# Paged grouped-query attention block with routed expert and adapter layers

A Trainium2 kernel in raw Bass, and a series of changes to it. Each change is traced through the code, then its result is given.

A first stage walks 32 pairs of sequences: it forms the residual rows and the queries, keys and values, rotates and normalises the queries and keys on the vector, scalar and pool engines, and stores all of these to scratch memory in HBM. A second stage gathers old and new key and value rows with indirect DMAs, computes masked softmax attention per pair, and runs the output, expert and adapter layers one and two pairs behind. Its tensors, made by `sbt` inside `with pb:`, are allocated after the first-stage tensors of `with pa:` have been released. All engines run one block without a barrier between the stages, so semaphores alone order them. `first_stage_done` waits for four first-stage counts: `s_qt` at 32, `s_wl` at 5, and `s_x1o` and `s_kvo` at 512.

## The inputs

The reference program's inputs, by name, type and shape:

~~~text
x: float32 [64, 64, 512]
itok_B_1_198: int32 [64]
itok_Bx257_0_4111: int32 [64, 257]
itok_B_37_3939: int32 [64]
itok_B_0_15: int32 [64]
itok_B_0_6: int32 [64]
L0_cond_weights: float32 [200, 64, 64]
L1_cond_Wq: float32 [512, 512]
L1_cond_Wk: float32 [256, 512]
L1_cond_Wv: float32 [256, 512]
L1_cond_Wo: float32 [512, 512]
L1_cond_q_norm_scale: float32 [64]
L1_cond_k_norm_scale: float32 [64]
L1_cond_k_blocks: float32 [4112, 4, 16, 64]
L1_cond_v_blocks: float32 [4112, 4, 16, 64]
L2_cond_W: float32 [16, 512, 512]
L2_cond_b: float32 [16, 512]
L3_cond_W: float32 [512, 512]
L3_cond_A: float32 [8, 16, 512]
L3_cond_Bm: float32 [8, 512, 16]
L3_cond_scalings: float32 [8]
~~~

## The kernel

This version passes the check below. Parts that the changes do not touch are left out, as marked.

~~~python
from contextlib import ExitStack
import concourse.bass as bass
from concourse import mybir
F32 = mybir.dt.float32
I32 = mybir.dt.int32
F32R = mybir.dt.float32r
BF16 = mybir.dt.bfloat16
ALU = mybir.AluOpType
ACT = mybir.ActivationFunctionType
AXX = mybir.AxisListType.X
NB, T, D = 64, 64, 512
PAIRS = NB // 2
P = 128
KC = D // P
H, G, HD = 8, 4, 64
GP = G // 2
BLOCK, NBLK, NPOOL = 16, 257, 4112
WINDOW = 256
SCALE = 256.0 ** -0.5
EPS = 1e-6
SLOTS = 21
SPAN = SLOTS * BLOCK
CH = SPAN // 3
NCH = 3
WSLOTS = 5
NW = NB * WSLOTS
SLOT_MAX = NBLK - SLOTS
RUNS, WRUNS = NBLK - SLOTS + 1, NBLK - WSLOTS + 1
MSPLIT = 512 // (2 * BLOCK)
A_MAX = (NBLK * BLOCK - T) - BLOCK * SLOT_MAX
MASKW = SPAN + A_MAX
BIG = float(1 << 17)
NEG = -1e30
KVW = 2 * G * HD
E, NA, RANK, S0 = 16, 8, 16, 200
BD_CLEARED = 3
IDENT_MADE = 5
N_CONST = 19
SPLACE = NB * SLOTS // 3
SPER = SLOTS // 3
SHIFTW = CH + (SPER - 1) * BLOCK
EARLY = 8
PI = 3.141592653589793
C1, C2 = 6.28125, 0.0019353071795864769
MAGIC = 12582912.0
class Pair:
    def __init__(self, i, par):
        self.i, self.par, self.n = i, par, i * 2 + par
    def move(self, by):
        return Pair(self.i + (self.par + by) // 2, (self.par + by) % 2)
def at(tile, per_tile, i):
    return tile * per_tile + (i + 1)
def wait(eng, sem, value):
    if isinstance(value, int) and value <= 0:
        return
    eng.wait_ge(sem, value)
def wait_all(eng, passed, *pairs):
    for sem, value in pairs:
        wait(eng, sem, value)
    eng.sem_inc(passed, 1)
def exact_products(mm, out, pairs, start, stop):
# ... lines 62 to 65 left out
def build(nc, t, out):
    ctx = ExitStack()
    with ctx:
        def sb(name, shape, dt=F32):
            return ctx.enter_context(nc.sbuf_tensor(name, shape, dt))
        def sem(name):
            return ctx.enter_context(nc.semaphore(name))
        bank = [ctx.enter_context(nc.psum_tensor(f"bank{i}", [P, 512], F32)) for i in range(8)]
        x1_d = nc.dram_tensor("x1_scratch", [PAIRS, P, D], F32).ap()
        qt_d = nc.dram_tensor("qt_scratch", [PAIRS, P, D], F32).ap()
        kv_d = nc.dram_tensor("kv_scratch", [NB * T, KVW], F32).ap()
        tab_d = nc.dram_tensor("tab_scratch", [NB, SLOTS], F32).ap()
        tabw_d = nc.dram_tensor("tabw_scratch", [NB, WSLOTS], F32).ap()
# ... lines 79 to 92 left out
        KVE = sb("KVE", [CH, 2 * NCH * KVW])
        idxs_e = sb("idxs_e", [CH, 2, 2 * NCH], I32)
        QT = sb("QT", [P, 2, KC, T])
# ... lines 96 to 98 left out
        NWL = KC * D * 2 + KC * P + D
        wlh = sb("wlh", [P, NWL], F32R)
        wll = sb("wll", [P, NWL], F32R)
        def late(tile, which):
            a, n = {"wo": (0, D), "w3": (KC * D, D), "a": (2 * KC * D, P), "b": (2 * KC * D + KC * P, D)}[which]
            k = 1 if which == "b" else KC
            return tile[:, a:a + k * n].rearrange("p (k n) -> p k n", k=k)
# ... lines 106 to 159 left out
        with pa:
            def sa(name, shape, dt=F32):
                return pa.enter_context(nc.sbuf_tensor(name, shape, dt))
# ... lines 163 to 167 left out
            X = sa("X", [P, D])
            X1 = sa("X1", [P, D])
            XTH = sa("XTH", [P, KC, P], F32R)
            XTL = sa("XTL", [P, KC, P], F32R)
            QK = sa("QK", [P, H + G, HD])
            SQ = sa("SQ", [P, H + G, HD])
            RT = sa("RT", [P, H + G, HD])
            SW = sa("SW", [P, H + G, HD])
            KVR = sa("KVR", [P, KVW])
            QR = sa("QR", [P, H, HD])
# ... lines 178 to 240 left out
            N_SMALL = 6
            block = ctx.enter_context(nc.Block())
            def bodies(eng, body, between={}):
                cuts = sorted({1, PAIRS - 3, PAIRS - 2, PAIRS - 1, PAIRS} | set(between))
                begin = 0
                for cut in cuts:
                    if cut + 1 - begin <= 2:
                        for p in range(begin, cut + 1):
                            body(p)
                    else:
                        with eng.Fori(begin, cut + 1) as p:
                            body(p)
                    begin = cut + 1
                    if cut in between:
                        between[cut]()
            def has_pair(q):
                return not isinstance(q, int) or 0 <= q < PAIRS
# ... lines 258 to 262 left out
            RTL, SWL = (X1[:, i * G * HD:(i + 1) * G * HD].rearrange("p (g d) -> p g d", g=G) for i in range(2))
            def is_last(p):
                return isinstance(p, int) and p == PAIRS - 1
            PREP = {}
            @block.vector
            def _(dve):
# ... lines 269 to 278 left out
                def both(ins_of):
                    for k, turn in (0, 0.0), (1, 0.25):
                        n[0] += 1
                        ins_of(k, turn).then_inc(s_prep, 1)
                    dve.wait_ge(s_prep, n[0])
                def angles(a, b):
# ... lines 285 to 410 left out
                def first(q):
                    dve.wait_ge(s_xin, at(q, 16, 15))
                    dve.wait_ge(s_l0, at(q, 1, 0))
                    wait(dve, s_x1o, 16 * q)
                    wait(dve, s_xtp, q)
                    v.tensor_tensor(X1[:, :], bank[0][:, :], X[:, :], ALU.add).then_inc(s_x1, 1)
# ... lines 417 to 421 left out
                R = 5
# ... lines 423 to 429 left out
                def keys_then_queries(p):
                    hh, done = HD // 2, R * p
                    dve.wait_ge(s_kve, p + 1)
                    dve.wait_ge(s_x1o, 16 * PAIRS)
                    dve.wait_ge(s_xtp, PAIRS)
                    for dst, tab in (RTL, tab1), (SWL, tab2):
# ... lines 436 to 468 left out
                def body(p):
                    if is_last(p):
                        return keys_then_queries(p)
                    if has_pair(p):
                        dve.wait_ge(s_qe, at(p, 1, 0))
                        wait(dve, s_sum, p)
                        rotated(p, 0, H, 0, 2)
                        wait(dve, s_qr, p)
                        rotated(p, 0, H, 0, 1)
                    if has_pair(p + 1) and not (isinstance(p, int) and p == 0):
                        turned(p + 1)
                    if not has_pair(p):
                        return
                    dve.wait_ge(s_kve, at(p, 1, 0))
                    rotated(p, H, H + G, 1, 1)
                    rotated(p, H, H + G, 1, 2)
                    v.tensor_reduce(ss[:, :], SQ[:, :, :], AXX, ALU.add).then_inc(s_rope, 1)
                    dve.wait_ge(s_rope, at(p, R, R - 1))
                    v.tensor_scalar(var[:, :], ss[:, :], 1.0 / HD, EPS, ALU.mult, ALU.add).then_inc(s_var, 1)
                    if has_pair(p + 2):
                        first(p + 2)
                    dve.wait_ge(s_sd, at(p, 1, 0))
                    v.reciprocal(ri[:, :], sd[:, :]).then_inc(s_ri, 1)
# ... lines 492 to 524 left out
                def late_low(i):
                    def run():
                        dve.wait_ge(s_wlh, i + 1)
                        part = slice(i * 1024, (i + 1) * 1024)
                        split(wlh[:, part], wll[:, part], wlr[:, part]).then_inc(s_wl, 1)
                    return run
                between = {p: go_on(1, rest) for p in (0, 1, 2, 4)}
# ... lines 532 to 543 left out
            def _(sp):
# ... lines 545 to 571 left out
                sp.dma_start(X[:, :], x_v[1]).then_inc(s_xin, 16)
                sp.dma_start(x1_d[0], X1[:, :]).then_inc(s_x1o, 16)
                def store_qt(q):
                    sp.wait_ge(s_qt, at(q, 1, 0))
                    sp.dma_start(qt_d[bass.ds(q, 1)], QT[:, :, :, :].rearrange("p b c t -> p (b c t)")
                                 ).then_inc(s_qto, 16)
                def body(p):
                    if has_pair(p + 2):
                        blocks(p + 2)
                    if has_pair(p + 1):
                        sp.wait_ge(s_x1, at(p + 1, 1, 0))
                        sp.dma_start(x1_d[bass.ds(p + 1, 1)], X1[:, :]).then_inc(s_x1o, 16)
                    if has_pair(p + 2):
                        sp.dma_start(X[:, :], x_v[bass.ds(p + 2, 1)]).then_inc(s_xin, 16)
                    if has_pair(p - 2) and not is_last(p - 1):
                        store_qt(p - 2)
                    if has_pair(p - 1):
                        if is_last(p - 1):
                            sp.wait_ge(s_krl, 1)
                        else:
                            sp.wait_ge(s_kr, at(p - 1, 1, 0))
                        sp.wait_ge(s_ve, at(p - 1, 1, 0))
                        rows = X if is_last(p - 1) else KVR
                        sp.dma_start(kvd_v[bass.ds(p - 1, 1)], rows[:, :]).then_inc(s_kvo, 16)
                    if is_last(p - 1):
                        store_qt(p - 2)
# ... lines 598 to 629 left out
                store_qt(PAIRS - 1)
                sp.wait_ge(s_x1o, 16 * PAIRS)
                sp.wait_ge(s_kvo, 16 * PAIRS)
            @block.gpsimd
            def _(pool):
                made = [0]
                def make(ins):
                    made[0] += 1
                    ins.then_inc(s_const, 1)
                    pool.wait_ge(s_const, made[0])
                def counting(tile, step, base, up):
                    make(nc.gpsimd.iota(tile, pattern=[[step, tile.shape[1]]], base=base, channel_multiplier=up))
# ... lines 642 to 667 left out
                def body(p):
                    if not has_pair(p) or is_last(p):
                        return
                    hh = HD // 2
                    g = nc.gpsimd
                    pool.wait_ge(s_rope, at(p, 5, 3))
                    g.tensor_tensor(RT[:, :, 0:hh], RT[:, :, 0:hh], SW[:, :, hh:HD], ALU.add).then_inc(s_rsum, 1)
                    pool.wait_ge(s_rsum, at(p, 1, 0))
                    g.tensor_tensor(RT[:, :, hh:HD], RT[:, :, hh:HD], SW[:, :, 0:hh], ALU.add).then_inc(s_sum, 1)
                    pool.wait_ge(s_sum, at(p, 1, 0))
                    pool.wait_ge(s_ri, at(p, 1, 0))
                    wait(pool, s_kvo, 16 * p)
                    g.tensor_tensor(KVR[:, 0:G * HD].rearrange("p (g d) -> p g d", g=G), RT[:, H:H + G, :],
                                    ri[:, H:H + G].unsqueeze(2).to_broadcast([P, G, HD]),
                                    ALU.mult).then_inc(s_kr, 1)
                    wait(pool, s_qtp, p)
                    g.tensor_tensor(QR[:, :, :], RT[:, 0:H, :], ri[:, 0:H].unsqueeze(2).to_broadcast([P, H, HD]),
                                    ALU.mult).then_inc(s_qr, 1)
                def pages():
                    pool.wait_ge(s_prep, PREP["rows"])
                    for out_, table, rows, runs in ((tabi21, "tab21", row21, RUNS), (tabi5, "tab5", row5, WRUNS)):
                        pool.indirect_dma_start(
                            out=out_[:, :], out_offset=None, in_=t[table],
                            in_offset=bass.IndirectOffsetOnAxis(ap=rows[:, 0:1], axis=0),
                            bounds_check=NB * runs - 1, oob_is_err=False).then_inc(s_tabg, 16)
                def first_rows(b, c):
                    def run():
                        if c == 0:
                            pool.wait_ge(s_idx, 1)
                            nc.gpsimd.tensor_copy(idxs_e[:, b, :], idxT[:, :, b:b + 1].rearrange("p a o -> p (a o)")
                                                  ).then_inc(s_reg_e[b], 1)
                            pool.wait_ge(s_reg_e[b], 1)
                        a = (b * NCH + c) * KVW
                        pool.indirect_dma_start(
                            out=KVE[:, a:a + KVW], out_offset=None, in_=t["pool"],
                            in_offset=bass.IndirectOffsetOnAxis(ap=idxs_e[:, b, c:c + 1], axis=0),
                            bounds_check=NPOOL * BLOCK - 1, oob_is_err=False).then_inc(s_old_e[b][c], 16)
                    return run
                early = {25: first_rows(0, 0), 26: in_turn(first_rows(0, 1), first_rows(0, 2))}
                early.update({27 + c: first_rows(1, c) for c in range(NCH)})
                bodies(pool, body, {9: pages} | early)
                pool.wait_ge(s_kvo, 16 * PAIRS)
                for c in range(NCH):
                    pool.wait_ge(s_old_e[0][c], 16)
                    pool.indirect_dma_start(
                        out=KVE[:, c * KVW:(c + 1) * KVW], out_offset=None, in_=kv_d,
                        in_offset=bass.IndirectOffsetOnAxis(ap=idxs_e[:, 0, NCH + c:NCH + c + 1], axis=0),
                        bounds_check=NB * T - 1, oob_is_err=False).then_inc(s_new_e[0], 16)
            @block.scalar
            def _(act):
                def copy(dst, src):
                    return nc.scalar.activation(dst, src, ACT.Copy)
# ... lines 720 to 728 left out
                turned(0)
                def sines(turn, a, b):
                    act.wait_ge(s_arg, turn)
                    nc.scalar.activation(trk[:, :, a:b], tr[:, :, a:b], ACT.Sin).then_inc(s_sin, 1)
                sines(1, 0, EARLY)
# ... lines 734 to 741 left out
                def keys_then_queries(p):
# ... lines 743 to 756 left out
                    copy(QT[:, :, :, :].rearrange("p b c t -> p c b t"),
                         bank[4][:, :].rearrange("p (c b t) -> p c b t", c=KC, b=2)).then_inc(s_qt, 1)
                    act.wait_ge(s_var, p + 2)
                    nc.scalar.activation(sd[:, 0:H], var[:, 0:H], ACT.Sqrt).then_inc(s_sd, 1)
                def body(p):
                    if is_last(p):
                        return keys_then_queries(p)
                    if has_pair(p):
                        act.wait_ge(s_qps, at(p, 1, 0))
                        wait(act, s_rope, 5 * p)
                        copy(QK[:, 0:H, :], bq)
                        nc.scalar.activation(SQ[:, 0:H, :], bq, ACT.Square).then_inc(s_qe, 1)
                        act.wait_ge(s_kvps, at(p, 1, 0))
                        copy(QK[:, H:H + G, :], bk)
                        nc.scalar.activation(SQ[:, H:H + G, :], bk, ACT.Square).then_inc(s_kve, 1)
                    if has_pair(p + 1):
                        turned(p + 1)
                    if has_pair(p - 1):
                        wait(act, s_qto, 16 * (p - 1))
                        act.wait_ge(s_qtp, at(p - 1, 1, 0))
                        copy(QT[:, :, :, :].rearrange("p b c t -> p c b t"),
                             bank[4][:, :].rearrange("p (c b t) -> p c b t", c=KC, b=2)).then_inc(s_qt, 1)
                    if has_pair(p):
                        act.wait_ge(s_var, at(p, 1, 0))
                        nc.scalar.activation(sd[:, :], var[:, :], ACT.Sqrt).then_inc(s_sd, 1)
                        wait(act, s_kvo, 16 * p)
                        copy(KVR[:, G * HD:KVW], bank[3][:, G * HD:KVW]).then_inc(s_ve, 1)
                bodies(act, body, {6: lambda: sines(2, EARLY, PAIRS)} |
                       {26: in_turn(late_high(0), late_high(1))} | {p: late_high(p - 25) for p in (27, 28, 29)})
            @block.tensor
            def _(pe):
# ... lines 788 to 835 left out
                def body(p):
                    if has_pair(p):
                        pe.wait_ge(s_xt, at(p, 1, 0))
                        if is_last(p):
                            keys_and_values(p)
                        wait(pe, s_qe, p)
                        for k in range(KC):
                            if isinstance(p, int) and p == 0:
                                pe.wait_ge(s_wq, k + 1)
                            last = exact_products(mm, bank[2][:, :], [(XTH[:, k, :], XTL[:, k, :], wqh[:, k, 0:512],
                                                                       wql[:, k, 0:512])], k == 0, k == KC - 1)
                        last.then_inc(s_qps, 1)
                        if isinstance(p, int) and p in middle:
                            middle[p]()
                        if not is_last(p):
                            keys_and_values(p)
                    if has_pair(p + 1):
                        xt(p + 1)
                    if has_pair(p + 2):
                        l0(p + 2)
                    if has_pair(p - 1):
                        pe.wait_ge(s_qr, at(p - 1, 1, 0))
                        wait(pe, s_qt, p - 1)
                        for c in range(KC):
                            last = nc.tensor.transpose(bank[4][:, c * P:(c + 1) * P],
                                                       QR[:, 2 * c:2 * c + 2, :].rearrange("p a b -> p (a b)"),
                                                       ident[:, :])
                        last.then_inc(s_qtp, 1)
# ... lines 864 to 874 left out
        with pb:
            def sbt(name, shape, dt=F32):
                return pb.enter_context(nc.sbuf_tensor(name, shape, dt))
            KV = [KVE[:, i * NCH * KVW:(i + 1) * NCH * KVW].rearrange("p (c f) -> p c f", c=NCH) for i in range(2)]
            KV += [sbt(f"KV{i}", [CH, NCH, KVW]) for i in range(2, 4)]
            idxs = [idxs_e[:, i, :] for i in range(2)] + [sbt(f"idxs{i}", [CH, 2 * NCH], I32) for i in range(2, 4)]
            FM = FM_e + [sbt(f"FM{i}", [P, SPAN]) for i in range(2, 4)]
            QB = [QB0, sbt("QB1", [P, 2, KC, T])]
            KT = [sbt(f"KT{i}", [P, GP, SPAN]) for i in range(2)]
            SM = [sbt(f"SM{i}", [P, SPAN]) for i in range(2)]
            PR = [sbt(f"PR{i}", [P, SPAN]) for i in range(2)]
            PT = [sbt(f"PT{i}", [CH, NCH, P]) for i in range(2)]
            OTH = sbt("OTH", [P, KC, 2, T], F32R)
            OTL = sbt("OTL", [P, KC, 2, T], F32R)
# ... lines 889 to 896 left out
            BB = sbt("BB", [P, D])
            XBB = sbt("XBB", [P, D])
            XO = sbt("XO", [P, D])
# ... lines 900 to 902 left out
            XAM = sbt("XAM", [P, 2, T])
            XAH = sbt("XAH", [P, P], F32R)
            XAL = sbt("XAL", [P, P], F32R)
# ... lines 906 to 928 left out
            s_x2p = sem("x2_turned")
            s_xt2 = sem("x2t_ready")
            s_bb = sem("bias_rows_in")
            s_xbb = sem("bias_added")
            s_l2 = sem("l2_done")
            s_x3 = sem("x3_ready")
            s_x3p = sem("x3_turned")
            s_xt3h = sem("x3t_high")
            s_xt3 = sem("x3t_ready")
            s_xa = sem("xa_done")
            s_xam = sem("xa_masked")
            s_xah = sem("xa_high")
            s_xal = sem("xa_split")
            s_l3 = sem("l3_done")
            s_xo = sem("out_ready")
            def first_stage_done(eng):
                eng.wait_ge(s_qt, PAIRS)
                eng.wait_ge(s_wl, 5)
                eng.wait_ge(s_x1o, 16 * PAIRS)
                eng.wait_ge(s_kvo, 16 * PAIRS)
            def bodies(eng, body):
                for n in range(4):
                    body(Pair(n // 2, n % 2), True, n >= 1, n >= 2)
                with eng.Fori(2, PAIRS // 2 - 1) as i:
                    body(Pair(i, 0), True, True, True)
                    body(Pair(i, 1), True, True, True)
                for n in range(PAIRS - 2, PAIRS + 2):
                    body(Pair(n // 2, n % 2), n < PAIRS, n <= PAIRS, True)
            def last_dense(p):
                return isinstance(p, int) and p == PAIRS
            def last_pair(pr):
                return isinstance(pr.n, int) and pr.n == PAIRS - 1
            @block.gpsimd
            def _(pool):
                def places(pr, b):
                    k, n = 2 * pr.par + b, pr.n * 2 + b
                    wait_all(pool, s_pass_pool, (s_new[k], 16 * NCH * pr.i))
                    nc.gpsimd.tensor_copy(idxs[k][:, :], idxT[:, :, bass.ds(n, 1)].rearrange("p a o -> p (a o)")
                                          ).then_inc(s_reg[k], 1)
                def body(pr, attention, dense, adapted):
                    if not attention:
                        return
                    p = pr.n
                    def used(b):
                        return 8 * (p - 2) + 4 * (b + 1)
                    def held(b):
                        k = 2 * pr.par + b
                        wait_all(pool, s_pass_pool, (s_pv, used(b)), (s_reg[k], at(pr.i, 1, 0)))
                        for c in range(NCH):
                            pool.indirect_dma_start(
                                out=KV[k][:, c, :], out_offset=None, in_=t["pool"],
                                in_offset=bass.IndirectOffsetOnAxis(ap=idxs[k][:, c:c + 1], axis=0),
                                bounds_check=NPOOL * BLOCK - 1, oob_is_err=False).then_inc(s_old[k][c], 16)
                    def fresh(b):
                        k = 2 * pr.par + b
                        for c in range(NCH):
                            wait_all(pool, s_pass_pool, (s_old[k][c], at(pr.i, 16, 15)))
                            pool.indirect_dma_start(
                                out=KV[k][:, c, :], out_offset=None, in_=kv_d,
                                in_offset=bass.IndirectOffsetOnAxis(ap=idxs[k][:, NCH + c:NCH + c + 1], axis=0),
                                bounds_check=NB * T - 1, oob_is_err=False).then_inc(s_new[k], 16)
                    first = isinstance(p, int) and p == 0
                    if not first:
                        held(0)
                        places(pr, 1)
                        fresh(0)
                        held(1)
                    else:
                        fresh(1)
                        first_stage_done(pool)
                    if not last_pair(pr):
                        places(pr.move(1), 0)
                    if not first:
                        fresh(1)
                bodies(pool, body)
            @block.sync
            def _(sp):
                first_stage_done(sp)
                def queries(pr):
                    wait(sp, s_s, 8 * (pr.n - 1))
                    sp.dma_start(QB[pr.par][:, :, :, :].rearrange("p b c t -> p (b c t)"),
                                 qt_d[bass.ds(pr.n, 1)]).then_inc(s_qin[pr.par], 16)
                def store(q):
                    sp.wait_ge(s_xo, at(q, 1, 0))
                    sp.dma_start(out_v[bass.ds(q, 1)], XO[:, :]).then_inc(s_ost, 16)
                def windows(pr):
                    for b in range(2):
                        k, n = 2 * pr.par + b, pr.n * 2 + b
                        m0 = sp.value_load(moff[0:1, bass.ds(n, 1)], min_val=0, max_val=A_MAX)
                        wait(sp, s_mx, 8 * (pr.n - 2) + 4 * (b + 1))
                        sp.dma_start(FM[k][:, :], mask[:, bass.ds(m0, SPAN)]).then_inc(s_fm[k], 16)
                def body(pr, attention, dense, adapted):
                    p = pr.n
                    def landed(b):
                        ahead = pr.move(1 + b)
                        if not (isinstance(p, int) and ahead.n >= PAIRS):
                            for c in range(NCH):
                                wait(sp, s_old[2 * ahead.par + 1 - b][c], at(ahead.i, 16, 15))
                    def weights(b):
                        e = sp.value_load(eid[0:1, bass.ds(p * 2 + b, 1)], min_val=0, max_val=E - 1)
                        wait(sp, s_l2, p - 1)
                        landed(b)
                        sp.dma_start(W2[pr.par][b][:, :], w2_v[bass.ds(e, 1)]).then_inc(s_w2in[pr.par][b], 16)
                    def bias_rows():
                        numbers = [sp.value_load(eid[0:1, bass.ds(p * 2 + b, 1)], min_val=0, max_val=E - 1)
                                   for b in range(2)]
                        wait(sp, s_xbb, p)
                        for b, e in enumerate(numbers):
                            sp.dma_start(BB[b * T:(b + 1) * T, :], b2_v[bass.ds(e, 1)]).then_inc(s_bb, 16)
                    if isinstance(p, int) and p == 0:
                        sp.wait_ge(s_new[1], 16 * NCH)
                    if isinstance(p, int) and p == 0:
                        sp.wait_ge(s_qto, 16 * PAIRS)
                    if attention and not last_pair(pr):
                        queries(pr.move(1))
                        windows(pr.move(1))
                    if isinstance(p, int) and p == 0:
                        sp.wait_ge(s_new[3], 16 * NCH)
                    if attention:
                        weights(0)
                    if adapted:
                        store(p - 2)
                    if not attention:
                        return
                    wait(sp, s_x2, p)
                    sp.dma_start(XB1[:, :], x1_d[bass.ds(p, 1)]).then_inc(s_x1in, 16)
                    bias_rows()
                    weights(1)
                bodies(sp, body)
                sp.wait_ge(s_ost, 16 * PAIRS)
            @block.scalar
            def _(act):
                first_stage_done(act)
                def copy(dst, src):
                    return nc.scalar.activation(dst, src, ACT.Copy)
                def keys(pr, b, gp):
                    act.wait_ge(s_ktp, at(pr.n, 4, 2 * b + gp))
                    copy(KT[b][:, gp, :], bank[4][:, 0:SPAN]).then_inc(s_kt, 1)
                def exp(p, u):
                    act.wait_ge(s_m, at(p, 8, u))
                    wait(act, s_ptp, p * 8 + u - 1)
                    nc.scalar.activation(PR[u % 2][:, :], SM[u % 2][:, :], ACT.Exp, bias=nb[:, u:u + 1],
                                         scale=SCALE, accum_out=rs[:, u:u + 1]).then_inc(s_e, 1)
                def probs(p, u):
                    act.wait_ge(s_ptp, at(p, 8, u))
                    wait(act, s_pv, p * 8 + u - 1)
                    copy(PT[u % 2][:, :, :].rearrange("p c t -> p (c t)"),
                         bank[2 + u % 2][0:CH, 0:NCH * P]).then_inc(s_pt, 1)
                def heads(p, b):
                    act.wait_ge(s_pv, at(p, 8, 4 * b + 3))
                    wait(act, s_o, p)
                    copy(OTH[:, :, b, :], bank[5][:, 0:256].rearrange("p (c t) -> p c t", c=KC)).then_inc(s_oth, 1)
                def body(pr, attention, dense, adapted):
                    p, q, r = pr.n, pr.n - 1, pr.n - 2
                    if adapted:
                        act.wait_ge(s_x3p, at(r, 1, 0))
                        copy(XTH3[:, :, :].rearrange("p k t -> p (k t)"), bank[7][:, :]).then_inc(s_xt3h, 1)
                    if dense:
                        probs(q, 6)
                        probs(q, 7)
                    if attention:
                        keys(pr, 0, 1)
                        exp(p, 0)
                        exp(p, 1)
                    if dense:
                        heads(q, 1)
                    if attention:
                        probs(p, 0)
                        probs(p, 1)
                        keys(pr, 1, 0)
                        exp(p, 2)
                        exp(p, 3)
                    if dense:
                        act.wait_ge(s_x2p, at(q, 1, 0))
                        copy(XT2[:, :, :, :].rearrange("p k b t -> p (k b t)"), bank[7][:, :]).then_inc(s_xt2, 1)
                    if attention:
                        probs(p, 2)
                        probs(p, 3)
                        keys(pr, 1, 1)
                        exp(p, 4)
                        exp(p, 5)
                        heads(p, 0)
                        probs(p, 4)
                        probs(p, 5)
                        if not last_pair(pr):
                            keys(pr.move(1), 0, 0)
                        exp(p, 6)
                        exp(p, 7)
                keys(Pair(0, 0), 0, 0)
                bodies(act, body)
            @block.vector
            def _(dve):
                first_stage_done(dve)
                v = nc.vector
                def low(dst, exact, high):
                    return v.tensor_tensor(dst, exact, high.bitcast(F32), ALU.subtract)
                def masked(pr, u):
                    p, k = pr.n, 2 * pr.par + u // 4
                    wait_all(dve, s_pass_dve, (s_fm[k], at(pr.i, 16, 15)), (s_e, p * 8 + u - 1), (s_s, at(p, 8, u)))
                    v.tensor_tensor_reduce(out=SM[u % 2][:, :], in0=bank[u % 2][:, 0:SPAN], in1=FM[k][:, :],
                                           scale=1.0, scalar=-3e38, op0=ALU.add, op1=ALU.max,
                                           accum_out=mx[:, u:u + 1]).then_inc(s_mx, 1)
                    dve.wait_ge(s_mx, at(p, 8, u))
                    v.tensor_scalar(nb[:, u:u + 1], mx[:, u:u + 1], -SCALE, None, ALU.mult).then_inc(s_m, 1)
                def norm(p, j):
                    dve.wait_ge(s_e, at(p, 8, 2 * j + 1))
                    v.reciprocal(rinv[:, 2 * j:2 * j + 2], rs[:, 2 * j:2 * j + 2]).then_inc(s_rinv, 1)
                    dve.wait_ge(s_rinv, at(p, 4, j))
# ... lines 1137 to 1146 left out
                def out_sum(r, of):
# ... lines 1148 to 1150 left out
                    v.tensor_tensor(XO[:, :], bank[of][:, :], XB3[:, :], ALU.add).then_inc(s_xo, 1)
                def body(pr, attention, dense, adapted):
                    p, q, r = pr.n, pr.n - 1, pr.n - 2
                    if attention:
# ... lines 1155 to 1194 left out
                        v.tensor_tensor(XBB[:, :], XB2[:, :], BB[:, :], ALU.add).then_inc(s_xbb, 1)
                    if last_dense(p):
                        out_sum(r, 0)
                        dve.wait_ge(s_xo, r + 1)
                    if attention:
                        masked(pr, 6)
                        masked(pr, 7)
                    if dense:
                        dve.wait_ge(s_xbb, at(q, 1, 0))
                        x3(q)
                    if attention:
                        norm(p, 3)
                bodies(dve, body)
            @block.tensor
            def _(pe):
                first_stage_done(pe)
                mm = nc.tensor.matmul
                wo_h, wo_l, w3_h, w3_l = late(wlh, "wo"), late(wll, "wo"), late(wlh, "w3"), late(wll, "w3")
                a_h, a_l, b_h, b_l = late(wlh, "a"), late(wll, "a"), late(wlh, "b"), late(wll, "b")
                def turn_x(tile, s_done):
                    for k in range(KC):
                        last = nc.tensor.transpose(bank[7][:, k * P:(k + 1) * P], tile[:, k * P:(k + 1) * P],
                                                   ident[:, :])
                    last.then_inc(s_done, 1)
                def keys(pr, b, gp):
                    k = 2 * pr.par + b
                    wait(pe, s_kt, 4 * pr.n + 2 * b + gp)
                    if gp == 0:
                        pe.wait_ge(s_new[k], at(pr.i, 16 * NCH, 16 * NCH - 1))
                    for c in range(NCH):
                        last = nc.tensor.transpose(bank[4][:, c * CH:(c + 1) * CH],
                                                   KV[k][:, c, gp * P:(gp + 1) * P], ident[0:CH, 0:CH])
                    last.then_inc(s_ktp, 1)
                def scores(pr, j):
                    p, b, gp = pr.n, j // 2, j % 2
                    if j == 0:
                        pe.wait_ge(s_qin[pr.par], at(pr.i, 16, 15))
                    pe.wait_ge(s_kt, at(p, 4, j))
                    wait(pe, s_mx, p * 8 + 2 * j)
                    for g2 in range(2):
                        rows = slice(g2 * HD, (g2 + 1) * HD)
                        mm(bank[g2][:, 0:SPAN],
                           QB[pr.par][rows, b, 2 * gp:2 * gp + 2, :].rearrange("p c t -> p (c t)"),
                           KT[b][rows, gp, :], start=True, stop=True).then_inc(s_s, 1)
                def turn(p, u):
                    pe.wait_ge(s_pn, at(p, 8, u))
                    wait(pe, s_pt, p * 8 + u - 1)
                    for c in range(NCH):
                        last = nc.tensor.transpose(bank[2 + u % 2][0:CH, c * P:(c + 1) * P],
                                                   PR[u % 2][:, c * CH:(c + 1) * CH], ident[:, :])
                    last.then_inc(s_ptp, 1)
                def values(pr, j):
                    p, b, gp = pr.n, j // 2, j % 2
                    pe.wait_ge(s_pt, at(p, 8, 2 * j + 1))
                    if gp == 0:
                        wait(pe, s_ot, 2 * p + b)
                    for c in range(NCH):
                        for g2 in range(2):
                            g = 2 * gp + g2
                            last = mm(bank[5][g2 * HD:(g2 + 1) * HD, gp * P:(gp + 1) * P],
                                      KV[2 * pr.par + b][:, c, (G + g) * HD:(G + g + 1) * HD], PT[g2][:, c, :],
                                      start=(c == 0), stop=(c == NCH - 1))
                            if c == NCH - 1:
                                last.then_inc(s_pv, 1)
                def output(q, a, b):
                    if a == 0:
                        pe.wait_ge(s_ot, at(q, 2, 1))
                    tok = [x[:, :, :, :].rearrange("p c b t -> p c (b t)") for x in (OTH, OTL)]
                    last = exact_products(mm, bank[7][:, :], [(tok[0][:, c, :], tok[1][:, c, :], wo_h[:, c, :],
                                                               wo_l[:, c, :]) for c in range(a, b)], a == 0, b == KC)
                    if b == KC:
                        last.then_inc(s_o, 1)
                def expert(pr, a, b):
                    if a == 0:
                        pe.wait_ge(s_xt2, at(pr.n, 1, 0))
                        wait(pe, s_xo, pr.n - 1)
                    for k in range(a, b):
                        for half in range(2):
                            if k == 0:
                                pe.wait_ge(s_w2in[pr.par][half], at(pr.i, 16, 15))
                            last = mm(bank[6][half * T:(half + 1) * T, :], XT2[:, k, half, :],
                                      W2[pr.par][half][:, k * D:(k + 1) * D], start=(k == 0), stop=(k == KC - 1),
                                      skip_group_check=True)
                    if b == KC:
                        last.then_inc(s_l2, 1)
# ... lines 1280 to 1284 left out
                def adapted_sum(r, of):
                    pe.wait_ge(s_xal, at(r, 1, 0))
                    exact_products(mm, bank[of][:, :], [(XAH[:, :], XAL[:, :], b_h[:, 0, :], b_l[:, 0, :])],
                                   False, True).then_inc(s_l3, 1)
                def busy(n):
                    for _ in range(n):
                        mm(bank[2][:, 0:P], ident[:, :], ident[:, :], start=True, stop=True)
                def last_output(before):
# ... lines 1293 to 1306 left out
                    busy(4)
                def dense3(a, b, start, of=6):
                    exact_products(mm, bank[of][:, :], [(*x3t[k], w3_h[:, k, :], w3_l[:, k, :]) for k in range(a, b)],
                                   start, False)
                def dense3_high(r):
                    pe.wait_ge(s_xt3h, at(r, 1, 0))
                    for k in range(KC):
                        for w in (w3_h, w3_l):
                            mm(bank[6][:, :], XTH3[:, k, :], w[:, k, :], start=k == 0 and w is w3_h, stop=False)
                def dense3_low():
                    for k in range(KC):
                        mm(bank[6][:, :], XTL3[:, k, :], w3_h[:, k, :], start=False, stop=False)
                def body(pr, attention, dense, adapted):
# ... lines 1320 to 1325 left out
                    if adapted:
                        pe.wait_ge(s_x3, at(r, 1, 0))
                        turn_x(XB3, s_x3p)
                    if not attention:
                        busy(6)
                    if dense:
                        turn(q, 6)
                        turn(q, 7)
                    if attention:
                        keys(pr, 0, 1)
                    if adapted:
                        dense3_high(r)
                        adapter(r, 7)
                    if dense:
                        values(before, 3)
                    if attention:
                        scores(pr, 1)
                        turn(p, 0)
                        turn(p, 1)
                        keys(pr, 1, 0)
                    if adapted:
                        dense3_low()
                        adapted_sum(r, 6)
                    if dense:
                        if adapted:
                            pe.wait_ge(s_xam, at(r, 1, 0))
                        output(q, 0, KC)
                    if attention:
                        values(pr, 0)
                    if attention:
                        scores(pr, 2)
                    if dense:
                        pe.wait_ge(s_x2, at(q, 1, 0))
                        turn_x(XB2, s_x2p)
                    if attention:
                        turn(p, 2)
                        turn(p, 3)
                        keys(pr, 1, 1)
                    if dense:
                        expert(before, 0, 2)
                    if attention:
                        values(pr, 1)
                    if attention:
                        scores(pr, 3)
                        turn(p, 4)
                        turn(p, 5)
                    if more:
                        keys(pr.move(1), 0, 0)
                    if dense:
                        expert(before, 2, KC)
                    if attention:
                        values(pr, 2)
                keys(Pair(0, 0), 0, 0)
                bodies(pe, body)
def kernel(**inputs):
    import numpy as np
    import concourse.bacc as bacc
    from concourse.bass_utils import run_bass_kernel_spmd
    a = {k: np.asarray(v) for k, v in inputs.items()}
    cond, tab, kv = a["itok_B_1_198"], a["itok_Bx257_0_4111"], a["itok_B_37_3939"]
    ident, adapter = a["itok_B_0_15"], a["itok_B_0_6"]
    order = [4 * gp + 2 * g2 + j for gp in range(GP) for j in range(2) for g2 in range(2)]
    wq = a["L1_cond_Wq"].reshape(H, HD, D)[order].reshape(H * HD, D)
    wo = a["L1_cond_Wo"].reshape(D, H, HD)[:, order].reshape(D, H * HD)
    def rows(pool):
        return pool.transpose(0, 2, 1, 3).reshape(NPOOL * BLOCK, G * HD)
    half = HD // 2
    arrays = {
        "x": a["x"].reshape(NB * T, D),
# ... lines 1395 to 1417 left out
    t = {k: nc.dram_tensor(f"in_{k}", v.shape, mybir.dt.from_np(v.dtype), kind="ExternalInput").ap()
         for k, v in arrays.items()}
    out = nc.dram_tensor("out_dram", (NB * T, D), F32, kind="ExternalOutput").ap()
# ... lines 1421 to 1424 left out
~~~

## The check

Each version is built for the chip and then run in the instruction-level simulator with its race detector on. The run must end, and the outputs must be finite and agree with the reference within bounds. A version can fail by a data race (a PSUM bank conflict among them), a semaphore race, a deadlock, NaN or inf, wrong values, a read of memory that it has not written, or a refusal by the build. The simulator fills memory that was never written with NaN and refuses most reads of bytes that still belong to an earlier tile.

## Change 1, to the kernel above

~~~diff
--- before.py
+++ after.py
@@ -960,6 +960,7 @@
                 return isinstance(pr.n, int) and pr.n == PAIRS - 1
             @block.gpsimd
             def _(pool):
+                first_stage_done(pool)
                 def places(pr, b):
                     k, n = 2 * pr.par + b, pr.n * 2 + b
                     wait_all(pool, s_pass_pool, (s_new[k], 16 * NCH * pr.i))
@@ -995,7 +996,6 @@
                         held(1)
                     else:
                         fresh(1)
-                        first_stage_done(pool)
                     if not last_pair(pr):
                         places(pr.move(1), 0)
                     if not first:
@@ -1003,7 +1003,6 @@
                 bodies(pool, body)
             @block.sync
             def _(sp):
-                first_stage_done(sp)
                 def queries(pr):
                     wait(sp, s_s, 8 * (pr.n - 1))
                     sp.dma_start(QB[pr.par][:, :, :, :].rearrange("p b c t -> p (b c t)"),
~~~

The pool's call of `first_stage_done` moves from after `fresh(1)` to the top of its second-stage body, and the sync engine's call is removed. Two things are to be checked: whether the sync engine's first loads into `QB[1]` and `FM[2]` are ordered, through `s_new[1]`, after the last first-stage uses of that memory, and whether the four counts can be reached before the pool issues `fresh(1)`.

At the end of its first stage the sync engine runs `store_qt(PAIRS - 1)`, which waits for `s_qt` at 32, and then waits for `s_x1o` and `s_kvo` at 512. The removed call therefore gave it only one more count, `s_wl` at 5. In its second-stage body with p = 0, `sp.wait_ge(s_new[1], 16 * NCH)` stands before `queries(pr.move(1))` and `windows(pr.move(1))`. Their own waits, on `s_s` at 0 and `s_mx` at -4, are skipped. The increments of `s_new[1]` come from the three gathers of `fresh(1)`, 3 × 16 = 48, and the pool issues these only after waiting for all four counts. The loads into `QB[1]` and `FM[2]` thus follow `s_wl` at 5 as well.

The scalar engine's `QT` copies raise `s_qt`, the vector engine's `late_low` raises `s_wl`, and first-stage sync DMAs raise the other two. The pool's share, `s_kr` and `s_qr` among it, is issued in its first-stage code. Every printed wait on `s_new` lies in second-stage code, behind these increments, so holding back `fresh(1)` closes no circle.

Verdict: it passes the check.

Result: the version passed the check.

## Change 2, on top of change 1

~~~diff
--- before.py
+++ after.py
@@ -1003,6 +1003,7 @@
                 bodies(pool, body)
             @block.sync
             def _(sp):
+                first_stage_done(sp)
                 def queries(pr):
                     wait(sp, s_s, 8 * (pr.n - 1))
                     sp.dma_start(QB[pr.par][:, :, :, :].rearrange("p b c t -> p (b c t)"),
@@ -1341,40 +1342,47 @@
                         scores(pr, 1)
                         turn(p, 0)
                         turn(p, 1)
-                        keys(pr, 1, 0)
                     if adapted:
-                        dense3_low()
+                        dense3(2, KC, False)
                         adapted_sum(r, 6)
+                    if attention:
+                        values(pr, 0)
                     if dense:
                         if adapted:
                             pe.wait_ge(s_xam, at(r, 1, 0))
-                        output(q, 0, KC)
-                    if attention:
-                        values(pr, 0)
+                        output(q, 0, 2)
                     if attention:
                         scores(pr, 2)
+                        turn(p, 2)
+                        turn(p, 3)
+                    if dense:
+                        output(q, 2, KC)
+                    if attention:
+                        values(pr, 1)
+                        pe.wait_ge(s_kt, at(p, 4, 2))
+                        keys(pr, 1, 1)
                     if dense:
                         pe.wait_ge(s_x2, at(q, 1, 0))
                         turn_x(XB2, s_x2p)
                     if attention:
-                        turn(p, 2)
-                        turn(p, 3)
-                        keys(pr, 1, 1)
-                    if dense:
-                        expert(before, 0, 2)
-                    if attention:
-                        values(pr, 1)
-                    if attention:
                         scores(pr, 3)
                         turn(p, 4)
                         turn(p, 5)
+                    if dense:
+                        expert(before, 0, 2)
+                    if attention:
+                        values(pr, 2)
                     if more:
+                        pe.wait_ge(s_kt, at(p, 4, 3))
                         keys(pr.move(1), 0, 0)
                     if dense:
                         expert(before, 2, KC)
-                    if attention:
-                        values(pr, 2)
+                    if more:
+                        pe.wait_ge(s_kt, at(p + 1, 4, 0))
+                        keys(pr.move(1), 0, 1)
                 keys(Pair(0, 0), 0, 0)
+                pe.wait_ge(s_kt, 1)
+                keys(Pair(0, 0), 0, 1)
                 bodies(pe, body)
 def kernel(**inputs):
     import numpy as np
~~~

The sync engine waits in `first_stage_done` again, and the tensor engine's body is reordered, with different `keys` calls and `dense3(2, KC, False)` in place of `dense3_low()`. Two things are to be checked: whether the `keys` transposes into `bank[4]` match the scalar engine's copies in order and number, and whether `bank[6]` receives each third-layer product exactly once.

Before its loop the tensor engine issues `keys(Pair(0, 0), 0, 0)`, waits for `s_kt` at 1 and issues `keys(Pair(0, 0), 0, 1)`, which brings `s_ktp` to 2. The body still holds `keys(pr, 0, 1)`. For pair 0 its `wait(pe, s_kt, 4 * pr.n + 2 * b + gp)` asks for 1, already met, so a third group of transposes writes `bank[4]`. The scalar engine's second copy, into `KT[0][:, 1, :]`, reads that bank once `s_ktp` is 2. Neither side waits for the other, and both span all 128 partitions; the Trainium skill's PSUM page makes this, when the two meet, a collision with wrong data. The order is broken too: `keys(pr, 1, 0)` is never issued, while the scalar engine's third copy expects it.

For `bank[6]`, `dense3_high` multiplies `XTH3` by both weight halves for k = 0 to 3. `dense3_low` added `XTL3` for all four k; `dense3(2, KC, False)` covers k = 2 and 3 only, so two low products are lost. That needs `adapted`, first true at pair 2, so the race in pair 0 is met first.

Verdict: it fails with a data race.

Result: the version failed with a data race.

~~~text
PsumBankConflict: PSUM bank conflict (core 0): Activation READ(bank4) and the earlier PE WRITE(bank4) both use PSUM bank 4, partitions 0-31, and nothing orders them: the earlier instruction is PE instruction #1149 and engine Activation is only synchronized with PE instructions through #1144. Two engines may not access one 2048-byte PSUM bank within the same 32-partition quadrant at the same time, reads included and whether or not their bytes overlap (here partitions 0-127 on PE and 0-127 on Activation): the bank is one single-ported RAM per partition and the hardware does not arbitrate. On trn2 the NEFF runs to completion and NRT reports TRAINIUM_NC_ERROR_TYPE_PSUM_COLLISION (NRT_EXEC_COMPLETED_WITH_ERR, code 1004), a colliding read can return corrupted data and a colliding Activation or DVE write is mostly dropped; measured for every pairing of a PE write, an Activation read or write and a DVE read or write in one block, clean across quadrants and across banks. Order the two with a semaphore wait, or put them on different banks. (neuron-cc's scheduler fences such pairs, in a pass concourse does not run; Tile serializes the accesses to each PSUM bank.)
[cut]
~~~

## Change 3, on top of change 1

~~~diff
--- before.py
+++ after.py
@@ -941,11 +941,6 @@
             s_xal = sem("xa_split")
             s_l3 = sem("l3_done")
             s_xo = sem("out_ready")
-            def first_stage_done(eng):
-                eng.wait_ge(s_qt, PAIRS)
-                eng.wait_ge(s_wl, 5)
-                eng.wait_ge(s_x1o, 16 * PAIRS)
-                eng.wait_ge(s_kvo, 16 * PAIRS)
             def bodies(eng, body):
                 for n in range(4):
                     body(Pair(n // 2, n % 2), True, n >= 1, n >= 2)
@@ -960,7 +955,6 @@
                 return isinstance(pr.n, int) and pr.n == PAIRS - 1
             @block.gpsimd
             def _(pool):
-                first_stage_done(pool)
                 def places(pr, b):
                     k, n = 2 * pr.par + b, pr.n * 2 + b
                     wait_all(pool, s_pass_pool, (s_new[k], 16 * NCH * pr.i))
@@ -1057,7 +1051,6 @@
                 sp.wait_ge(s_ost, 16 * PAIRS)
             @block.scalar
             def _(act):
-                first_stage_done(act)
                 def copy(dst, src):
                     return nc.scalar.activation(dst, src, ACT.Copy)
                 def keys(pr, b, gp):
@@ -1117,7 +1110,6 @@
                 bodies(act, body)
             @block.vector
             def _(dve):
-                first_stage_done(dve)
                 v = nc.vector
                 def low(dst, exact, high):
                     return v.tensor_tensor(dst, exact, high.bitcast(F32), ALU.subtract)
@@ -1206,7 +1198,6 @@
                 bodies(dve, body)
             @block.tensor
             def _(pe):
-                first_stage_done(pe)
                 mm = nc.tensor.matmul
                 wo_h, wo_l, w3_h, w3_l = late(wlh, "wo"), late(wll, "wo"), late(wlh, "w3"), late(wll, "w3")
                 a_h, a_l, b_h, b_l = late(wlh, "a"), late(wll, "a"), late(wlh, "b"), late(wll, "b")
~~~

The function `first_stage_done` and its remaining calls, on the pool, scalar, vector and tensor engines, are removed. Two things are to be checked: whether the tensor engine's first `keys` transposes into `bank[4]` are ordered after the scalar engine's last copy of that bank into `QT`, and whether each first write to second-stage memory, such as `idxs[2]`, follows the last first-stage use of those bytes.

The scalar engine's last copy of `bank[4]` into `QT` is in its trip p = 32 and waits for `s_qto` at 496. The sync engine issues the store that completes this count after its last `kvd_v` store, which brings `s_kvo` to 512. The tensor engine's first `keys` skips `s_kt` at 0 and waits for `s_new[0]` at 48, from three gathers that the pool issues after `s_kvo` at 512. Nothing in that chain includes the last copy, so the transposes into `bank[4]` are unordered against it.

With p = 0 the pool runs `fresh(1)` and then `places(pr.move(1), 0)`. There k = 2, the wait on `s_new[2]` is for 0 and is skipped, and the copy writes `idxs[2]`, which `sbt` allocates behind `KV2` and `KV3`, 2 × 1536 = 3072 float32 columns into the released first-stage memory. The declaration of `wlr` is left out; if it opens that memory, `idxs[2]` lies on its columns from 3072 on. The vector engine's `late_low(3)` reads columns 3072 to 4095 of `wlr` once `s_wlh` is 4, and of the four removed counts `s_wl` is the one that this read raises. No printed line waits for `s_wl` any more, so, unless a left-out wait orders it, the read can meet overwritten bytes. This race can be met first: the pool's copy waits for none of the three gathers of `s_new[0]` to land, while the transposes wait for all three.

Verdict: it fails with a data race.

Result: the version failed with a data race.

~~~text
RaceCondition: Single-core race (core 0)
READ(wlr) without proper synchronization with prior op WRITE(idxs2) which is Pool instruction #165, but this READ is only synchronized with Pool instructions through #158.
Prior Instruction I-2627 :  PL TensorCopy out=[dt.int32@idxs2_set:[[6, 112], [1, 6]]] in=[dt.int32@idxT_set+2:[[384, 112], [64, 6]]]  update:S[gather_args2]++1
Current Instruction I-975 : DVE TensorTensor wait:S[late_high]>=4 out=[dt.float32r@wll_set+3072:[[5120, 128], [1, 1024]]] in=[dt.float32@wlr_set+3072:[[5120, 128], [1, 1024]], dt.float32@wlh_set+3072:[[5120, 128], [1, 1024]]] op=AluOpType.subtract  update:S[late_split]++1
~~~

## Change 4, on top of change 1

~~~diff
--- before.py
+++ after.py
@@ -1003,6 +1003,7 @@
                 bodies(pool, body)
             @block.sync
             def _(sp):
+                first_stage_done(sp)
                 def queries(pr):
                     wait(sp, s_s, 8 * (pr.n - 1))
                     sp.dma_start(QB[pr.par][:, :, :, :].rearrange("p b c t -> p (b c t)"),
@@ -1057,7 +1058,6 @@
                 sp.wait_ge(s_ost, 16 * PAIRS)
             @block.scalar
             def _(act):
-                first_stage_done(act)
                 def copy(dst, src):
                     return nc.scalar.activation(dst, src, ACT.Copy)
                 def keys(pr, b, gp):
~~~

The sync engine calls `first_stage_done` again, and the scalar engine's call is removed. Two things are to be checked: whether the scalar engine's first copy into `KT[0]` is ordered, through `s_ktp`, after every first-stage use of that memory, and whether its first write of `PR[0]` in `exp` is ordered in the same way through `s_m`.

The tensor engine still begins with `first_stage_done(pe)`, and only then issues `keys(Pair(0, 0), 0, 0)`, whose last transpose raises `s_ktp` to 1. The scalar engine's first second-stage instruction is the copy in its own `keys(Pair(0, 0), 0, 0)`, behind `act.wait_ge(s_ktp, at(pr.n, 4, 2 * b + gp))`, a wait for 1. That value exists only after `s_qt` was 32, `s_wl` 5, and `s_x1o` and `s_kvo` 512. These cover the late splits, the row stores, and the scalar engine's own last `QT` copy, which itself follows the transposes of `QR` through `s_qtp`. The write of `KT[0]` comes after all of them.

For `exp(0, 0)` the wait on `s_ptp` is for -1 and is skipped; the one on `s_m` is for 1. `masked` raises `s_m` on the vector engine, which keeps `first_stage_done(dve)`, and it does so after `s_s` is 1, a product of the tensor engine. `PR[0]` is ordered by both. The sync engine's restored call needs counts that first-stage code alone raises, so it cannot block.

Verdict: it passes the check.

Result: the version passed the check.

## Change 5, on top of change 4

~~~diff
--- before.py
+++ after.py
@@ -1058,6 +1058,7 @@
                 sp.wait_ge(s_ost, 16 * PAIRS)
             @block.scalar
             def _(act):
+                first_stage_done(act)
                 def copy(dst, src):
                     return nc.scalar.activation(dst, src, ACT.Copy)
                 def keys(pr, b, gp):
@@ -1117,7 +1118,6 @@
                 bodies(act, body)
             @block.vector
             def _(dve):
-                first_stage_done(dve)
                 v = nc.vector
                 def low(dst, exact, high):
                     return v.tensor_tensor(dst, exact, high.bitcast(F32), ALU.subtract)
~~~

The scalar engine calls `first_stage_done` again, and the vector engine's call is removed. Two things are to be checked: whether the vector engine's first write of `SM[0]` in `masked` is ordered, through `s_s`, after every first-stage use of that memory, and whether its first write of `rinv` in `norm` is ordered likewise through `s_e`.

`masked(pr, 0)` for pair 0 passes a `wait_all` with three terms: `s_fm[0]` at 16, `s_e` at -1, which is skipped, and `s_s` at 1. Among the printed lines only `scores` raises `s_s`, on the tensor engine, whose second-stage code begins with `first_stage_done(pe)`. When `s_s` is 1, therefore, `s_qt` has been 32, `s_wl` 5, and `s_x1o` and `s_kvo` 512. The vector engine's own late splits are among the work counted, since each `late_low` raises `s_wl` when it completes. The write of `SM[0]` comes after them, and `mx` and `nb` are written by that instruction and the next one behind it.

`norm(0, 0)` waits for `s_e` at `at(p, 8, 2 * j + 1)`, which is 2, before it writes `rinv`. Both increments come from `exp` on the scalar engine, which stands behind `first_stage_done(act)`. The two `exp` calls need `s_m` at 1 and 2, which `masked` gives for u = 0 and 1; there the `s_e` waits are for -1 and 0 and are skipped. The chain is ordered and has no circle.

Verdict: it passes the check.

Result: the version passed the check.
